# A change to a kernel

A Trainium2 kernel in Tile for eight cores. Each change is traced through the code before it is run; then its result is given, and at the end why.

## The inputs

From the reference program:

~~~python
kernel_name = 'mk_vit_tower_postln_d1_tok_img512_r4_294afb'
~~~

The reference program's inputs, by name, type and shape, before any split over the cores:

~~~text
x: bfloat16 [64, 3, 224, 224]
L0_tok_conv_w: bfloat16 [128, 3, 16, 16]
L0_tok_conv_b: bfloat16 [128]
L0_tok_cls_token: bfloat16 [1, 1, 128]
L0_tok_pos_emb: bfloat16 [1, 197, 128]
L0_tok_ln_f: bfloat16 [128]
L0_tok_ln1_0: bfloat16 [128]
L0_tok_qkv_0: bfloat16 [384, 128]
L0_tok_wo_0: bfloat16 [128, 128]
L0_tok_ln2_0: bfloat16 [128]
L0_tok_gate_0: bfloat16 [344, 128]
L0_tok_up_0: bfloat16 [344, 128]
L0_tok_down_0: bfloat16 [128, 344]
L0_tok_ln1_1: bfloat16 [128]
L0_tok_qkv_1: bfloat16 [384, 128]
L0_tok_wo_1: bfloat16 [128, 128]
L0_tok_ln2_1: bfloat16 [128]
L0_tok_gate_1: bfloat16 [344, 128]
L0_tok_up_1: bfloat16 [344, 128]
L0_tok_down_1: bfloat16 [128, 344]
L0_attn_Wq: bfloat16 [8, 16]
L0_attn_Wk: bfloat16 [8, 16]
L0_attn_Wv: bfloat16 [8, 16, 16]
L0_attn_Wm: bfloat16 [128, 128]
L0_ffn_ln_g: bfloat16 [128]
L0_ffn_ln_b: bfloat16 [128]
L0_ffn_w_r: bfloat16 [8, 128]
L0_ffn_b_r: bfloat16 [8]
L0_ffn_W1: bfloat16 [8, 128, 512]
L0_ffn_b1: bfloat16 [8, 512]
L0_ffn_W2: bfloat16 [8, 512, 128]
L0_ffn_b2: bfloat16 [8, 128]
~~~

## The kernel

This version passes the check below.

~~~python
import ml_dtypes
import numpy as np
import concourse.bass as bass
from concourse import mybir
F32 = mybir.dt.float32
BF = mybir.dt.bfloat16
ALU = mybir.AluOpType
ACTF = mybir.ActivationFunctionType
AX = mybir.AxisListType
NPAIR = 4
T = 198
TP = 2 * T
TH = T // 2
FT = [(0, 128), (128, 128), (256, 88)]
def input_shard_spec():
    return {"x": (("core_a", "core_b", "hbm"), None, None, None)}
def _bf(a):
    return np.asarray(a, np.float32).astype(ml_dtypes.bfloat16)
def _consts():
    p = np.arange(128)
    h, r = p // 16, p % 16
    bd = (h[:, None] == h[None, :]).astype(np.float32)
    rq = 0.5 * np.isin(r, [0, 1, 2, 7, 8, 9, 3, 4]).astype(np.float32)
    rk = 0.5 * np.isin(r, [0, 1, 2, 7, 8, 9, 5, 6]).astype(np.float32)
    m = np.arange(128)
    pad = [((p[:, None] == 64 * g + 16 * (m // 32)[None] + (m % 32)[None]) & ((m % 32) < 16)[None]).astype(np.float32) for g in range(2)]
    sel = (p[:, None] == 32 * np.arange(4)[None] + 16).astype(np.float32)
    cb = np.concatenate([np.eye(128), np.ones((128, 128)), bd, bd * rq[None], bd * rk[None], *pad, sel], 1)
    cf = np.zeros((128, 16), np.float32)
    cf[:, 0] = (p >= 58) & (p < 127)
    cf[:, 1] = np.isin(r, [0, 1, 2, 7, 8, 9])
    cf[:, 2] = np.where(np.isin(r, [3, 4, 5, 6]), -1.0, 0)
    cf[:, 3] = np.where(np.isin(r, [2, 9, 4]), -1.0, 0)
    cf[:, 4] = np.where(np.isin(r, [1, 8, 6]), -1.0, 0)
    cf[:, 5] = np.isin(r, [5, 6])
    for i in range(2):
        cf[:, 6 + 2 * i] = h % 2 == i
        cf[:, 7 + 2 * i] = np.isin(r, [3, 4]) & (h % 2 == i)
    cf = np.concatenate([cf, np.eye(128), np.full((128, 4), -0.5), 2 * np.eye(128)], 1).astype(np.float32)
    return _bf(cb), cf
class K:
    def __init__(self, tc, ins, outs):
        self.tc, self.nc, self.outs = tc, tc.nc, [o[:] for o in outs]
        self.ins = {k: v[:] for k, v in ins.items()}
    def setup(self):
        nc, ins = self.nc, self.ins
        W = self.W
        cb, cf = _consts()
        self.cb = W.tile([128, 900], BF, name="cb")
        self.cf = W.tile([128, 276], F32, name="cf")
        nc.sync.dma_start(out=self.cb[:], in_=nc.inline_tensor(cb, "kc_cb")[:])
        self.ident = self.cb[:, 0:128]
        self.ones = self.cb[:, 128:256]
        self.bd = self.cb[:, 256:384]
        self.pad = [self.cb[:, 640:768], self.cb[:, 768:896]]
        self.sel = self.cb[:, 896:900]
        self.identf = self.cf[:, 16:144]
        self.nhalf = self.cf[:, 144:148]
        self.ident2 = self.cf[:, 148:276]
        cw2 = self.sb([128, 16, 2, 64], BF, "hid", 3)
        nc.vector.memset(cw2[:].rearrange("p a b c -> p (a b c)"), 0.0)
        vec = W.tile([48, 128], BF, name="vecraw")
        nc.gpsimd.memset(vec[:], 0.0)
        self.xt = {}
        cw = self.sb([128, 768], BF, "cwraw", 1)
        nc.scalar.dma_start(out=cw[:], in_=ins["L0_tok_conv_w"].rearrange("d c p q -> d (c p q)"))
        self.load_x(0)
        nc.sync.dma_start(out=self.cf[:], in_=nc.inline_tensor(cf, "kc_cf")[:])
        for i, n in enumerate(["L0_tok_conv_b", "L0_tok_cls_token", "L0_tok_ln1_0", "L0_tok_ln2_0"]):
            src = ins[n][0] if n == "L0_tok_cls_token" else ins[n].rearrange("(o d) -> o d", o=1)
            nc.scalar.dma_start(out=vec[i : i + 1, :], in_=src)
        pe = self.sb([128, 2, 128], BF, "peraw", 1)
        nc.scalar.dma_start(out=pe[:, 0], in_=ins["L0_tok_pos_emb"][0, 0:128])
        nc.scalar.dma_start(out=pe[0:69, 1], in_=ins["L0_tok_pos_emb"][0, 128:197])
        self.raw0 = self.load_layer(0, nc.scalar)
        self.load_x(1)
        for j in range(2):
            nc.vector.tensor_copy(cw2[:, :, j, 0:48], cw[:].rearrange("d (k q) -> d q k", q=16))
        self.cw = W.tile([128, 16, 128], BF, name="cwT")
        for g in range(2):
            ps = self.pm([128, 1024], BF)
            for i in range(8):
                nc.tensor.transpose(ps[:, 128 * i : 128 * i + 128], cw2[:, 8 * g + i].rearrange("d a b -> d (a b)"), self.ident)
            dst = self.cw[:, 8 * g : 8 * g + 8].rearrange("p a b -> p (a b)")
            nc.vector.tensor_copy(dst, ps[:])
        self.vec = W.tile([128, 48], F32, name="vec")
        self.load_vec(vec[0:16], slice(0, 4))
        ps = self.pm([128, 1024], BF)
        nc.tensor.transpose(ps[:, 0:128], pe[:, 0], self.ident)
        nc.tensor.transpose(ps[:, 128:197], pe[0:69, 1], self.ident[0:69, 0:69])
        self.pos = W.tile([128, T], F32, name="pos")
        nc.vector.tensor_scalar(self.pos[:, 1:197], ps[:, 1:197], self.vec[:, 0:1], None, ALU.add)
        nc.vector.tensor_scalar(self.pos[:, 0:1], ps[:, 0:1], self.vec[:, 1:2], None, ALU.add)
        nc.vector.tensor_copy(self.pos[:, 197:198], self.pos[:, 0:1])
        self.va = []
        for i in range(6):
            t = W.tile([128, 2, 8, 32], BF, name=f"va{i}")
            nc.vector.memset(t[:, 0, :, 16:32], 1.0)
            nc.vector.tensor_copy(t[:, 1, :, 16:32], self.cf[:, 0:1].unsqueeze(2).to_broadcast([128, 8, 16]))
            self.va.append(t)
        self.nva = 0
        self.rc = W.tile([128, 24, 16], BF, name="rcall")
        self.nrc = 0
        self.cm = None
        self.m4 = W.tile([128, 2], F32, name="m4")
        nc.vector.memset(self.m4[:], 1.0)
        nc.vector.tensor_copy(self.m4[:, 1:2], self.cf[:, 0:1])
    def load_vec(self, raw, rows):
        ps = self.pm([128, 1024], BF)
        n = raw.shape[0]
        self.nc.tensor.transpose(ps[:, 0:n], raw, self.ident[0:n, 0:n])
        self.nc.vector.tensor_copy(self.vec[:, rows], ps[:, rows.start % 16 : rows.start % 16 + rows.stop - rows.start])
    def setup_late(self):
        nc, ins, W = self.nc, self.ins, self.W
        vec = W.tile([48, 128], BF, name="vecraw2")
        nc.gpsimd.memset(vec[:], 0.0)
        for i, n in enumerate(["L0_tok_ln1_1", "L0_tok_ln2_1", "L0_ffn_ln_g", "L0_ffn_ln_b", "L0_attn_Wq", "L0_attn_Wk"]):
            src = ins[n].rearrange("h d -> (h d)") if "attn" in n else ins[n]
            nc.sync.dma_start(out=vec[i : i + 1, :], in_=src.rearrange("(o d) -> o d", o=1))
        nc.sync.dma_start(out=vec[16:48, :], in_=ins["L0_ffn_b1"].rearrange("e (f d) -> (e f) d", d=128))
        raw1 = self.load_layer(1, nc.sync)
        wv = W.tile([128, 16], BF, name="wvraw")
        nc.sync.dma_start(out=wv[:], in_=ins["L0_attn_Wv"].rearrange("h d e -> (h d) e"))
        wm = W.tile([128, 128], BF, name="wmraw")
        nc.sync.dma_start(out=wm[:], in_=ins["L0_attn_Wm"])
        nc.sync.dma_start(out=vec[6:7, :], in_=ins["L0_tok_ln_f"].rearrange("(o d) -> o d", o=1))
        return vec, raw1, wv, wm
    def setup_late2(self, vec, raw1, wv, wm):
        nc, W = self.nc, self.W
        ps = self.pm([128, 1024], BF)
        nc.tensor.transpose(ps[:, 0:48], vec[:], self.ident[0:48, 0:48])
        nc.vector.tensor_copy(self.vec[:, 4:11], ps[:, 0:7])
        self.lnd = W.tile([128, 128], F32, name="lnd")
        nc.gpsimd.tensor_scalar(self.lnd[:], self.identf, self.vec[:, 10:11], 1.0, ALU.mult, ALU.mult)
        nc.vector.tensor_copy(self.vec[:, 16:48], ps[:, 16:48])
        yield
        yield from self.layer_weights_gen(1, raw1)
        yield
        self.awv = W.tile([128, 128], BF, name="awv")
        nc.gpsimd.tensor_tensor(
            self.awv[:].rearrange("p (h e) -> p h e", e=16),
            self.bd.rearrange("p (h e) -> p h e", e=16),
            wv[:].unsqueeze(1).to_broadcast([128, 8, 16]),
            ALU.mult,
        )
        aqk = W.tile([128, 2, 128], BF, name="aqk")
        self.awq, self.awk = aqk[:, 0], aqk[:, 1]
        nc.gpsimd.tensor_scalar(self.awq, self.cb[:, 384:512], self.vec[:, 8:9], None, ALU.mult)
        nc.gpsimd.tensor_scalar(self.awk, self.cb[:, 512:640], self.vec[:, 9:10], None, ALU.mult)
        self.awm = W.tile([128, 2, 128], BF, name="awm")
        self.pad_heads(self.awm, wm[:])
    def setup_experts(self):
        nc, ins, W = self.nc, self.ins, self.W
        self.w1 = W.tile([128, 8, 512], BF, name="w1")
        nc.sync.dma_start(out=self.w1[:], in_=ins["L0_ffn_W1"].rearrange("e d f -> d e f"))
        self.w2 = W.tile([128, 8, 4, 128], BF, name="w2")
        nc.sync.dma_start(out=self.w2[:], in_=ins["L0_ffn_W2"].rearrange("e (t f) d -> f e t d", f=128))
        wr = W.tile([8, 128], BF, name="wrraw")
        nc.sync.dma_start(out=wr[:], in_=ins["L0_ffn_w_r"])
        ps = self.pm([128, 1024], BF)
        nc.tensor.transpose(ps[:, 0:8], wr[:], self.ident[0:8, 0:8])
        self.wr = W.tile([128, 8], BF, name="wr")
        nc.vector.tensor_copy(self.wr[:], ps[:, 0:8])
        self.br = W.tile([128, 8], BF, name="br")
        nc.sync.dma_start(out=self.br[:], in_=ins["L0_ffn_b_r"].partition_broadcast(128))
        self.b2 = W.tile([8, 128], BF, name="b2")
        nc.sync.dma_start(out=self.b2[:], in_=ins["L0_ffn_b2"])
    def load_x(self, pr):
        nc, ins = self.nc, self.ins
        t = self.sb([128, 14, 224], BF, "hid", 3)
        self.xt[pr] = t
        for j in range(2):
            for c in range(3):
                eng = (nc.sync, nc.scalar, nc.gpsimd)[(c + j) % 3] if pr == 0 else nc.sync
                eng.dma_start(
                    out=t[64 * j + 16 * c : 64 * j + 16 * c + 16],
                    in_=ins["x"][2 * pr + j, c].rearrange("(h p) w -> p h w", p=16),
                )
    def load_x_at(self, i):
        t = self.sb([128, 14, 224], BF, "hid", 3)
        self.xt[0] = t
        for j in range(2):
            for c in range(3):
                self.nc.sync.dma_start(
                    out=t[64 * j + 16 * c : 64 * j + 16 * c + 16],
                    in_=self.ins["x"][bass.ds(2 * i + j, 1), c].rearrange("o (h p) w -> p (o h) w", p=16),
                )
    def load_layer(self, l, eng):
        ins = self.ins
        q = self.sb([128, 3, 128], BF, "qkvraw", 1)
        eng.dma_start(out=q[:], in_=ins[f"L0_tok_qkv_{l}"].rearrange("(a p) d -> p a d", p=128))
        wo = self.sb([128, 128], BF, "woraw", 1)
        eng.dma_start(out=wo[:], in_=ins[f"L0_tok_wo_{l}"])
        gu = self.sb([128, 2, 3, 128], BF, "guraw", 1)
        for i, n in enumerate(["gate", "up"]):
            w = ins[f"L0_tok_{n}_{l}"]
            eng.dma_start(out=gu[:, i, 0:2], in_=w[0:256].rearrange("(a p) d -> p a d", p=128))
            eng.dma_start(out=gu[0:88, i, 2], in_=w[256:344])
        dn = self.sb([128, 344], BF, "dnraw", 1)
        eng.dma_start(out=dn[:], in_=ins[f"L0_tok_down_{l}"])
        return q, wo, gu, dn
    def layer_weights_gen(self, l, raw):
        nc, W = self.nc, self.W
        q, wo, gu, dn = raw
        ln1 = self.vec[:, 2 + 2 * l : 3 + 2 * l]
        ln2 = self.vec[:, 3 + 2 * l : 4 + 2 * l]
        r = {}
        r["q"] = W.tile([128, 128], BF, name=f"wq{l}")
        r["v"] = W.tile([128, 128], BF, name=f"wv{l}")
        r["ke"] = W.tile([128, 128], BF, name=f"wke{l}")
        r["ko"] = W.tile([128, 128], BF, name=f"wko{l}")
        r["o"] = W.tile([128, 2, 128], BF, name=f"wo{l}")
        wot = self.sb([128, 128], BF, "wot", 1)
        r["d"] = W.tile([128, 3, 128], BF, name=f"wd{l}")
        r["gu"] = W.tile([128, 2, 344], BF, name=f"wgu{l}")
        self.wl.append(r)
        def scaled(out, in_, sc):
            if l == 0:
                nc.scalar.activation(out, in_, ACTF.Copy, scale=sc)
            else:
                nc.vector.tensor_scalar(out, in_, sc, None, ALU.mult)
        for n in ("ke", "ko"):
            nc.vector.memset(r[n][:], 0.0)
        ps = self.pm([128, 1024], BF)
        for i in range(3):
            nc.tensor.transpose(ps[:, 128 * i : 128 * i + 128], q[:, i], self.ident)
        nc.vector.tensor_scalar(r["q"][:], ps[:, 0:128], ln1, None, ALU.mult)
        nc.vector.tensor_scalar(r["v"][:], ps[:, 256:384], ln1, None, ALU.mult)
        for n, o in (("ke", 0), ("ko", 1)):
            nc.vector.tensor_scalar(
                r[n][:].rearrange("p (h d) -> p h d", d=16)[:, o::2, :],
                ps[:, 128:256].rearrange("p (h d) -> p h d", d=16)[:, o::2, :],
                ln1, None, ALU.mult,
            )
        yield
        ps = self.pm([128, 1024], BF)
        nc.tensor.transpose(ps[:, 384:512], wo[:], self.ident)
        for i in range(3):
            w = FT[i][1]
            nc.tensor.transpose(ps[0:w, 512 + 128 * i : 640 + 128 * i], dn[:, FT[i][0] : FT[i][0] + w], self.ident)
        nc.vector.tensor_copy(wot[:], ps[:, 384:512])
        for i in range(3):
            w = FT[i][1]
            scaled(r["d"][0:w, i], ps[0:w, 512 + 128 * i : 640 + 128 * i], 0.5)
        yield
        self.pad_heads(r["o"], wot[:])
        ps = self.pm([128, 1024], BF)
        for i in range(2):
            for a in range(3):
                w = FT[a][1]
                nc.tensor.transpose(ps[:, 384 * i + 128 * a : 384 * i + 128 * a + w], gu[0:w, i, a], self.ident[0:w, 0:w])
        for i in range(2):
            scaled(r["gu"][:, i], ps[:, 384 * i : 384 * i + 344], ln2)
    def pad_heads(self, dst, w):
        ps = self.pm([128, 512], F32)
        for g in range(2):
            self.nc.tensor.matmul(ps[:, 128 * g : 128 * g + 128], lhsT=self.pad[g], rhs=w, start=True, stop=True)
        self.nc.vector.tensor_copy(dst[:].rearrange("p a b -> p (a b)"), ps[:, 0:256])
    def pm(self, shape, dt):
        return self.P.tile(shape, dt, tag="m", name="pm")
    def sb(self, shape, dt, tag, bufs=2):
        return self.S.tile(shape, dt, tag=tag, name=tag, bufs=bufs)
    @staticmethod
    def tok(i):
        o = (i // 2) * T + (i % 2) * 70
        return slice(o, o + 128)
    @staticmethod
    def tok2(i):
        o = (i // 2) * T + (i % 2) * TH
        return slice(o, o + TH)
    def embed(self, pr):
        nc = self.nc
        xs = [self.sb([128, T], F32, f"x{2 * pr + j}", 1) for j in range(2)]
        xt = self.xt[pr][:].rearrange("p h (w q) -> p h w q", q=16)
        ps = [self.pm([128, 512], F32) for _ in range(2)]
        for q in range(16):
            for j in range(2):
                sl = slice(64 * j, 64 * j + 48)
                nc.tensor.matmul(ps[j][:, 0:196], lhsT=self.cw[sl, q], rhs=xt[sl, :, :, q], start=(q == 0), stop=(q == 15))
        yield 9
        for j in range(2):
            nc.vector.tensor_tensor(xs[j][:, 1:197], ps[j][:, 0:196], self.pos[:, 1:197], ALU.add)
            nc.vector.tensor_copy(xs[j][:, 0:198:197], self.pos[:, 0:198:197])
            self.xs[2 * pr + j] = xs[j]
            self.sq[2 * pr + j] = self.square(xs[j], nc.vector)
    def square(self, x, eng=None):
        sq = self.sb([128, T], BF, "sq", 6)
        (eng or self.nc.gpsimd).tensor_tensor(sq[:], x[:], x[:], ALU.mult)
        return sq
    def shared(self):
        if self.cm is None:
            self.cm = self.pm([128, 512], F32)
        return self.cm
    def rms_cols(self, sq, split=False, o=456, dt=F32):
        nc = self.nc
        cm = self.shared()
        ms = cm[:, o : o + 2]
        n = TH if split else 128
        for i in range(2):
            lhsT = sq[:, i:T:2] if split else sq[:, self.tok(i)]
            nc.tensor.matmul(ms[0:n, i : i + 1], lhsT=lhsT, rhs=self.ones[:, 0:1], start=True, stop=True)
        yield 1.3
        ve = self.sb([128, 2], F32, "ve", 8)
        nc.vector.tensor_scalar(ve[0:n], ms[0:n], 1.0 / 128, 1e-6, ALU.mult, ALU.add)
        r = self.sb([128, 2], dt, "rr" if dt == F32 else "rb", 8)
        with nc.allow_low_precision(reason="the scale feeds a bf16 product"):
            nc.gpsimd.tensor_tensor(r[0:n], ve[0:n], self.nhalf[0:n, 0:2], ALU.pow)
        return r
    def norm_a(self, sq, o=456):
        return self.rms_cols(sq, o=o, dt=BF)
    def norm_b(self, x, r):
        nc = self.nc
        bc = self.shared()[:, 256:454]
        for i, (t0, t1) in enumerate(((0, 128), (128, 198))):
            nc.tensor.matmul(
                bc[:, t0:t1], lhsT=r[:, i : i + 1].to_broadcast([128, 128]), rhs=self.ident[:, 128 - (t1 - t0) : 128], start=True, stop=True
            )
        yield 1.5
        h = self.sb([128, T], BF, "h", 6)
        nc.vector.tensor_tensor(h[:], x[:], bc, ALU.mult)
        return h
    def vmm(self, hT, wv, ps):
        for i in range(2):
            self.nc.tensor.matmul(ps[:, 256 + 128 * i : 384 + 128 * i], lhsT=hT[:, self.tok(i)], rhs=wv, start=True, stop=True)
    def vaug(self, ps):
        va = self.va[self.nva % 6]
        self.nva += 1
        self.nc.vector.tensor_tensor(
            va[:, :, :, 0:16],
            ps[:, 256:512].rearrange("p (a h d) -> p a h d", a=2, d=16),
            self.m4[:].unsqueeze(2).unsqueeze(3).to_broadcast([128, 2, 8, 16]),
            ALU.mult,
        )
        return va
    def scores(self, k, q, scale):
        nc = self.nc
        st = [self.P.tile([128, 2, 512], F32, tag="s", name="s", bufs=2) for _ in range(2)]
        for j in range(2):
            for g in range(4):
                sl = slice(32 * g, 32 * g + 32)
                nc.tensor.matmul(st[g // 2][:, g % 2, T * j : T * j + T], lhsT=k[sl, self.tok(j)], rhs=q[sl, 0:T], start=True, stop=True)
        ps = []
        for s in st:
            p = self.sb([128, 2, TP], BF, "p", 8)
            nc.scalar.activation(p[:], s[:, :, 0:TP], ACTF.Exp, scale=scale)
            ps.append(p)
        return ps
    def scores_max(self, k, q, scale):
        nc = self.nc
        ps = [self.sb([128, 2, TP], BF, "p", 8) for _ in range(2)]
        for g in range(4):
            sl = slice(32 * g, 32 * g + 32)
            for i in range(2):
                s = self.P.tile([128, 2, 512], F32, tag="s", name="s", bufs=2)[:, 0, 0:T]
                nc.tensor.matmul(s, lhsT=q[sl, self.tok(i)], rhs=k[sl, 0:T], start=True, stop=True)
                mx = self.sb([128, 2], F32, "ve", 8)
                nc.vector.tensor_reduce(mx[:, 0:1], s, AX.X, ALU.max)
                nc.vector.tensor_scalar(mx[:, 1:2], mx[:, 0:1], -scale, None, ALU.mult)
                e = self.sb([128, T], BF, "h", 6)
                nc.scalar.activation(e[:], s, ACTF.Exp, scale=scale, bias=mx[:, 1:2])
                tp = self.pm([128, 1024], BF)
                for j in range(2):
                    nc.tensor.transpose(tp[:, 128 * j : 128 * j + 128], e[:, self.tok(j)], self.ident)
                for j in range(2):
                    if i == 0:
                        dst, src = slice(T * j, T * j + 128), slice(128 * j, 128 * j + 128)
                    else:
                        dst, src = slice(T * j + 128, T * j + T), slice(128 * j + 58, 128 * j + 128)
                    nc.vector.tensor_copy(ps[g // 2][:, g % 2, dst], tp[:, src])
        return ps
    def pv(self, pt, va, on_act):
        nc = self.nc
        o = self.P.tile([128, 512], F32, tag="o", name="o", bufs=1)
        for g in range(2):
            for j in range(2):
                for c in range(4):
                    h = 4 * g + c
                    nc.tensor.matmul(
                        o[32 * c : 32 * c + 32, T * g : T * g + T],
                        lhsT=va[:, j, h, :],
                        rhs=pt[h % 2][h // 4][:, h // 2 % 2, T * j : T * j + T],
                        start=(j == 0), stop=(j == 1),
                    )
        raw = self.sb([128, TP], BF, "raw", 3)
        if on_act:
            nc.scalar.copy(raw[:], o[:, 0:TP])
        else:
            nc.vector.tensor_copy(raw[:], o[:, 0:TP])
        yield 5
        for i in range(2):
            for g in range(2):
                nc.tensor.matmul(
                    o[:, 400 + 8 * i + 4 * g : 404 + 8 * i + 4 * g],
                    lhsT=raw[:, T * g + 70 * i : T * g + 70 * i + 128], rhs=self.sel, start=True, stop=True,
                )
        rc = self.rc[:, self.nrc]
        self.nrc += 1
        with nc.allow_low_precision(reason="softmax scale feeds a bf16 matmul"):
            nc.vector.reciprocal(rc, o[:, 400:416])
        return o, raw, rc
    def pv_scale(self, o, raw, rc):
        nc = self.nc
        for g in range(2):
            for i, (t0, t1) in enumerate(((0, 128), (128, 198))):
                for c in range(4):
                    nc.tensor.matmul(
                        o[32 * c : 32 * c + 32, T * g + t0 : T * g + t1],
                        lhsT=rc[:, 8 * i + 4 * g + c : 8 * i + 4 * g + c + 1].to_broadcast([128, 32]),
                        rhs=self.ident[:, 128 - (t1 - t0) : 128],
                        start=True, stop=True,
                    )
        oT = self.sb([128, 2, T], BF, "oT", 4)
        nc.vector.tensor_tensor(oT[:].rearrange("p a t -> p (a t)"), raw[:], o[:, 0:TP], ALU.mult)
        return oT
    def qke(self, h, w):
        nc = self.nc
        ps = self.pm([128, 512], F32)
        nc.tensor.matmul(ps[:, 0:T], lhsT=w["q"][:], rhs=h[:], start=True, stop=True)
        nc.tensor.matmul(ps[:, T:TP], lhsT=w["ke"][:], rhs=h[:], start=True, stop=True)
        qk = self.sb([128, TP], BF, "q", 6)
        nc.scalar.copy(qk[:], ps[:, 0:TP])
        return qk
    def kov(self, h, w):
        nc = self.nc
        ps = self.pm([128, 512], F32)
        nc.tensor.matmul(ps[:, 0:T], lhsT=w["ko"][:], rhs=h[:], start=True, stop=True)
        self.vmm(h, w["v"][:], ps)
        ko = self.sb([128, T], BF, "ko", 6)
        nc.scalar.copy(ko[:], ps[:, 0:T])
        return ko, self.vaug(ps)
    def wo(self, x, w, oT):
        nc = self.nc
        ps = self.shared()
        for g in range(2):
            nc.tensor.matmul(ps[:, 0:T], lhsT=w["o"][:, g], rhs=oT[:, g], start=(g == 0), stop=(g == 1))
        yield 1.4
        nc.vector.tensor_tensor(x[:], x[:], ps[:, 0:T], ALU.add)
        return self.square(x)
    def glu1(self, w, h):
        nc = self.nc
        a = self.sb([128, 3, T], BF, "a", 4)
        pg = self.pm([128, 512], F32)
        for i in range(2):
            nc.tensor.matmul(pg[:, T * i : T * i + T], lhsT=w["gu"][:, 0, FT[i][0] : FT[i][0] + 128], rhs=h[:], start=True, stop=True)
        th = self.sb([128, TP], BF, "th", 3)
        nc.scalar.activation(th[:], pg[:, 0:TP], ACTF.Tanh, scale=0.5)
        t1 = self.sb([128, TP], BF, "t1", 3)
        nc.vector.scalar_tensor_tensor(t1[:], th[:], 1.0, pg[:, 0:TP], ALU.add, ALU.mult)
        yield 5
        pu = self.pm([128, 512], F32)
        for i in range(2):
            nc.tensor.matmul(pu[:, T * i : T * i + T], lhsT=w["gu"][:, 1, FT[i][0] : FT[i][0] + 128], rhs=h[:], start=True, stop=True)
        nc.vector.tensor_tensor(a[:, 0:2].rearrange("p a t -> p (a t)"), t1[:], pu[:, 0:TP], ALU.mult)
        return a
    def glu2(self, w, h, a):
        nc = self.nc
        pg = self.pm([128, 512], F32)
        for i in range(2):
            nc.tensor.matmul(pg[0:88, T * i : T * i + T], lhsT=w["gu"][:, i, 256:344], rhs=h[:], start=True, stop=True)
        th = self.sb([128, TP], BF, "th", 3)
        nc.scalar.activation(th[0:88, 0:T], pg[0:88, 0:T], ACTF.Tanh, scale=0.5)
        t1 = self.sb([128, TP], BF, "t1", 3)
        nc.vector.scalar_tensor_tensor(t1[0:88, 0:T], th[0:88, 0:T], 1.0, pg[0:88, 0:T], ALU.add, ALU.mult)
        nc.vector.tensor_tensor(a[0:88, 2], t1[0:88, 0:T], pg[0:88, T:TP], ALU.mult)
    def down(self, x, w, a):
        nc = self.nc
        ps = self.shared()
        for i, (f0, fw) in enumerate(FT):
            nc.tensor.matmul(ps[:, 0:T], lhsT=w["d"][0:fw, i], rhs=a[0:fw, i], start=(i == 0), stop=(i == 2))
        yield 1.4
        nc.vector.tensor_tensor(x[:], x[:], ps[:, 0:T], ALU.add)
        return self.square(x)
    def ln_stats(self, x4, n):
        nc = self.nc
        mv = self.sb([128, 4, 2], F32, "mv", 6)
        st = self.sb([128, 4, 6], F32, "st", 4)
        for i in range(n):
            nc.vector.bn_stats(st[0:TH, i], x4[:, i])
        for i in range(n):
            nc.vector.bn_aggr(mv[0:TH, i], st[0:TH, i])
        ve = self.sb([128, 4], F32, "ve", 8)
        nc.vector.tensor_scalar(ve[0:TH, 0:n].unsqueeze(2), mv[0:TH, 0:n, 1:2], 1e-5, None, ALU.add)
        r = self.sb([128, 4], F32, "lr", 8)
        nc.gpsimd.tensor_tensor(r[0:TH, 0:n], ve[0:TH, 0:n], self.nhalf[0:TH, 0:n], ALU.pow)
        return mv[0:TH], r[0:TH]
    def neg_mean(self, mv, r, n):
        nm = self.sb([128, 4], F32, "nm", 6)[0:TH]
        self.nc.vector.scalar_tensor_tensor(nm[:, 0:n].unsqueeze(2), mv[:, 0:n, 0:1], -1.0, r[:, 0:n].unsqueeze(2), ALU.mult, ALU.mult)
        return nm
    def trans2(self, x2):
        tp = self.pm([128, 1024], BF)[:, 0:200].rearrange("p (a t) -> p a t", a=2)
        for i in range(2):
            self.nc.tensor.transpose(tp[:, i, 0:TH], x2[:, i], self.ident[0:TH, 0:TH])
        return tp[:, :, 0:TH]
    def pre2a(self, sq):
        return (yield from self.rms_cols(sq, True))
    def pre2b(self, x, r):
        nc = self.nc
        ps = self.pm([128, 512], F32)
        for i in range(2):
            nc.tensor.matmul(ps[0:TH, 128 * i : 128 * i + 128], lhsT=x[:, i:T:2], rhs=self.lnd[:], start=True, stop=True)
        h0 = self.sb([128, 2, 128], F32, "h0", 9)[0:TH]
        for i in range(2):
            nc.scalar.activation(h0[:, i], ps[0:TH, 128 * i : 128 * i + 128], ACTF.Copy, scale=r[0:TH, i : i + 1])
        yield 6
        return h0, *self.ln_stats(h0, 2)
    def pre2c(self, h0, mv, rs):
        nc = self.nc
        nm = self.neg_mean(mv, rs, 2)
        xn = self.sb([128, 2, 128], BF, "xn", 4)[0:TH]
        for i in range(2):
            nc.gpsimd.tensor_scalar(xn[:, i], h0[:, i], rs[:, i : i + 1], nm[:, i : i + 1], ALU.mult, ALU.add)
        return xn
    def pre2d(self, xn):
        tp = self.trans2(xn)
        xT = self.sb([128, T], BF, "h", 6)
        self.nc.scalar.copy(xT[:].rearrange("p (a t) -> p a t", a=2), tp)
        return xT
    def pre2e(self, xT):
        nc = self.nc
        cf = self.cf
        ps = self.pm([128, 512], F32)
        nc.tensor.matmul(ps[:, 0:T], lhsT=self.awq, rhs=xT[:], start=True, stop=True)
        nc.tensor.matmul(ps[:, T:TP], lhsT=self.awk, rhs=xT[:], start=True, stop=True)
        w = self.sb([128, TP], F32, "qw", 2)
        nc.scalar.activation(w[:], ps[:, 0:TP], ACTF.Identity, scale=cf[:, 2:3], bias=cf[:, 1:2])
        v = self.sb([128, TP], F32, "qv", 2)
        nc.vector.tensor_tensor(v[:], w[:], ps[:, 0:TP], ALU.mult)
        hi = self.sb([128, TP], BF, "qhi", 2)
        nc.vector.tensor_copy(hi[:], v[:])
        yield 6
        pv = self.pm([128, 512], F32)
        self.vmm(xT, self.awv[:], pv)
        return hi, v, self.vaug(pv)
    def pre2f(self, hi, v, va):
        nc = self.nc
        cf = self.cf
        qk = self.sb([128, TP], BF, "q", 6)
        qf = self.sb([128, T], BF, "qf", 2)
        kf = self.sb([128, T], BF, "kf", 2)
        ko = self.sb([128, T], BF, "ko", 6)
        nc.vector.scalar_tensor_tensor(kf[:], hi[:, T:TP], cf[:, 4:5], v[:, T:TP], ALU.mult, ALU.add)
        nc.vector.scalar_tensor_tensor(qf[:], hi[:, 0:T], cf[:, 3:4], v[:, 0:T], ALU.mult, ALU.add)
        nc.vector.tensor_scalar(qk[:, 0:T], qf[:], cf[:, 5:6], None, ALU.add)
        nc.scalar.activation(qk[:, T:TP], kf[:], ACTF.Identity, scale=cf[:, 6:7], bias=cf[:, 7:8])
        nc.gpsimd.tensor_scalar(ko[:], kf[:], cf[:, 8:9], cf[:, 9:10], ALU.mult, ALU.add)
        return qk, ko, va
    def post2a(self, im, h0, oT):
        nc = self.nc
        pr, j = divmod(im, 2)
        if j == 0:
            self.h1[pr] = self.sb([128, 4, 128], F32, f"h1_{pr}", 1)[0:TH]
            self.hh[pr] = self.sb([128, TP], BF, f"hh{pr}", 1)
        ps = self.shared()
        for i in range(2):
            for g in range(2):
                nc.tensor.matmul(ps[0:TH, 128 * i : 128 * i + 128], lhsT=oT[:, g, self.tok2(i)], rhs=self.awm[:, g], start=(g == 0), stop=(g == 1))
        yield 1.4
        u = self.sb([128, 2, 128], F32, "u", 4)[0:TH]
        nc.vector.scalar_tensor_tensor(
            u.rearrange("p a b -> p (a b)"), h0.rearrange("p a b -> p (a b)"), 2.0, ps[0:TH, 0:256], ALU.mult, ALU.add
        )
        return u, *self.ln_stats(u, 2)
    def post2b(self, im, u, mv, r1):
        nc = self.nc
        pr, j = divmod(im, 2)
        h1 = self.h1[pr]
        nm = self.neg_mean(mv, r1, 2)
        for i in range(2):
            nc.gpsimd.tensor_scalar(h1[:, 2 * j + i], u[:, i], r1[:, i : i + 1], nm[:, i : i + 1], ALU.mult, ALU.add)
        t = self.sb([128, 2], F32, "t4", 4)[0:TH]
        nc.vector.tensor_tensor(t, r1[:, 0:2], r1[:, 0:2], ALU.mult)
        nc.vector.tensor_tensor(t.unsqueeze(2), t.unsqueeze(2), mv[:, 0:2, 1:2], ALU.mult)
        nc.vector.tensor_scalar(t, t, 1e-5, None, ALU.add)
        r2 = self.sb([128, 4], F32, "lr", 8)[0:TH]
        nc.gpsimd.tensor_tensor(r2[:, 0:2], t, self.nhalf[0:TH, 0:2], ALU.pow)
        return r2
    def post2c(self, im, r2):
        nc = self.nc
        pr, j = divmod(im, 2)
        hn = self.sb([128, 2, 128], BF, "xn", 4)[0:TH]
        for i in range(2):
            nc.scalar.activation(hn[:, i], self.h1[pr][:, 2 * j + i], ACTF.Copy, scale=r2[:, i : i + 1])
        return hn
    def post2d(self, im, hn):
        pr, j = divmod(im, 2)
        tp = self.trans2(hn)
        hh = self.hh[pr][:, T * j : T * j + T].rearrange("p (a t) -> p a t", a=2)
        self.nc.vector.tensor_scalar(hh, tp, self.vec[:, 6:7], self.vec[:, 7:8], ALU.mult, ALU.add)
    def gates(self, pr, h1, hh):
        nc = self.nc
        ps = self.pm([128, 512], F32)[0:TH]
        for i in range(4):
            nc.tensor.matmul(ps[:, 8 * i : 8 * i + 8], lhsT=hh[:, self.tok2(i)], rhs=self.wr[:], start=True, stop=True)
        lg = self.sb([128, 4, 8], F32, "lg")[0:TH]
        nc.vector.tensor_tensor(
            lg, ps[:, 0:32].rearrange("p (a e) -> p a e", e=8), self.br[0:TH].unsqueeze(1).to_broadcast([TH, 4, 8]), ALU.add
        )
        mx = self.sb([128, 4, 8], F32, "mx")[0:TH]
        for i in range(4):
            nc.vector.max(mx[:, i], lg[:, i])
        sm = self.sb([128, 4], F32, "sm")[0:TH]
        nc.vector.tensor_tensor(sm.unsqueeze(2), mx[:, :, 0:1], mx[:, :, 1:2], ALU.add)
        df = self.sb([128, 4, 8], F32, "df")[0:TH]
        nc.vector.scalar_tensor_tensor(df, lg, 2.0, sm.unsqueeze(2).to_broadcast([TH, 4, 8]), ALU.mult, ALU.subtract)
        yield
        th = self.sb([128, 4, 8], F32, "gth")[0:TH]
        nc.scalar.activation(th, df, ACTF.Tanh, scale=0.5)
        mk = self.sb([128, 4, 8], F32, "mk")[0:TH]
        nc.vector.tensor_tensor(mk, lg, mx[:, :, 1:2].to_broadcast([TH, 4, 8]), ALU.is_ge)
        nc.vector.tensor_scalar(th, th, 0.5, 0.5, ALU.mult, ALU.add)
        gt = self.sb([128, 4, 32], BF, "gt", 2)[0:TH]
        nc.vector.memset(gt, 0.0)
        nc.vector.tensor_tensor(gt[:, :, 0:8], th, mk, ALU.mult)
        yield
        tp = self.pm([128, 1024], BF)
        nc.tensor.transpose(tp[:, 0:TH], gt.rearrange("p a b -> p (a b)"), self.ident[0:TH, 0:TH])
        gT = self.sb([128, 128], BF, "gT")
        nc.vector.tensor_copy(gT[:, 0:TH], tp[:, 0:TH])
        self.gd[pr] = self.D.tile([8, TP], BF, name=f"gd{pr}")
        for i in range(4):
            nc.sync.dma_start(out=self.gd[pr][:, self.tok2(i)], in_=gT[32 * i : 32 * i + 8, 0:TH])
    def experts(self, prs, tags):
        tc, nc = self.tc, self.nc
        nb = len(prs)
        gf = self.sb([8, 2, TP], BF, "gf", 2)
        gbc = []
        for b, pr in enumerate(prs):
            t = self.sb([128, 8, TP], BF, "hid", 3)
            nc.sync.dma_start(out=t[:], in_=self.gd[pr].partition_broadcast(128))
            nc.sync.dma_start(out=gf[:, b], in_=self.gd[pr][:])
            gbc.append(t)
        yield False
        acc, hq, pend = [], [], []
        def mult():
            hd, e, f = hq.pop(0)
            hg = self.sb([128, 2, TP], BF, "hg", 5)
            if nb == 1:
                nc.vector.tensor_tensor(hg[:], hd[:], gbc[0][:, e].unsqueeze(1).to_broadcast([128, 2, TP]), ALU.mult)
            else:
                for b in range(2):
                    nc.vector.tensor_tensor(hg[:, b], hd[:, b], gbc[b][:, e], ALU.mult)
            pend.append((hg, e, f))
        def w2():
            hg, e, f = pend.pop(0)
            if not acc:
                acc.extend(self.P.tile([128, 512], F32, tag=t, name=t, bufs=1 if t == "o" else None) for t in tags)
                if nb == 1:
                    for i in range(4):
                        nc.tensor.matmul(
                            acc[0][0:TH, 128 * i : 128 * i + 128], lhsT=gf[:, 0, self.tok2(i)], rhs=self.b2[:], start=(i == 0), stop=False
                        )
            elif nb == 1 and f == 0 and e >= 4:
                i = e - 4
                nc.tensor.matmul(
                    acc[0][0:TH, 128 * i : 128 * i + 128], lhsT=self.ident2[0:TH, 0:TH], rhs=self.h1[prs[0]][:, i], start=False, stop=False
                )
            for b in range(2):
                if nb == 1:
                    for i in range(4):
                        nc.tensor.matmul(
                            acc[0][0:TH, 128 * i : 128 * i + 128], lhsT=hg[:, b, self.tok2(i)], rhs=self.w2[:, e, f + b],
                            start=False, stop=(e == 7 and f + b == 3 and i == 3),
                        )
                else:
                    nc.tensor.matmul(acc[b][:, 0:TP], lhsT=self.w2[:, e, f], rhs=hg[:, b], start=(e == 0 and f == 0), stop=False)
        for e in range(8):
            for f in range(0, 4, 3 - nb):
                s = self.P.tile([128, 2, 512], F32, tag="s", name="s", bufs=2)
                hd = self.sb([128, 2, TP], BF, "p", 8)
                for b in range(2):
                    fb = f + b if nb == 1 else f
                    nc.tensor.matmul(
                        s[:, b, 0:TP], lhsT=self.w1[:, e, 128 * fb : 128 * fb + 128], rhs=self.hh[prs[b % nb]][:], start=True, stop=True
                    )
                if nb == 1:
                    for b in range(2):
                        nc.scalar.activation(hd[:, b], s[:, b, 0:TP], ACTF.Gelu, bias=self.vec[:, 16 + 4 * e + f + b : 17 + 4 * e + f + b])
                else:
                    nc.scalar.activation(hd[:], s[:, :, 0:TP], ACTF.Gelu, bias=self.vec[:, 16 + 4 * e + f : 17 + 4 * e + f])
                hq.append((hd, e, f))
                if not self.hold:
                    for _ in range(min(2, len(hq))):
                        mult()
                    for _ in range(min(2, max(len(pend) - 2, 0))):
                        w2()
                yield e == 7 and f + 3 - nb >= 4
        while hq:
            mult()
        while pend:
            w2()
            yield True
        us = []
        if nb == 1:
            with tc.manual_schedule(engines={mybir.EngineType.DVE, mybir.EngineType.PE}):
                for j in range(2):
                    u = acc[0][0:TH, 256 * j : 256 * j + 256].rearrange("p (a b) -> p a b", a=2)
                    us.append((prs[0], j, u, *self.ln_stats(u, 2)))
                for pr, j, u, mv, r in us:
                    y = self.y[pr][0:TH, 2 * j : 2 * j + 2] if pr < NPAIR - 1 else self.ylast[j][0:TH]
                    if j == 1:
                        nm = self.neg_mean(mv, r, 2)
                    for i in range(2):
                        if j == 0:
                            nc.vector.tensor_scalar(y[:, i], u[:, i], mv[:, i, 0:1], r[:, i : i + 1], ALU.subtract, ALU.mult)
                        else:
                            nc.scalar.activation(y[:, i], u[:, i], ACTF.Identity, scale=r[:, i : i + 1], bias=nm[:, i : i + 1])
                    self.done(pr, j)
            return
        else:
            for b in range(nb):
                nc.tensor.matmul(acc[b][:, 0:TP], lhsT=self.b2[:], rhs=gf[:, b], start=False, stop=True)
            at = []
            for b in range(nb):
                t = self.sb([128, TP], F32, "qw", 2)
                (nc.vector.tensor_copy if b == 0 else nc.scalar.copy)(t[:], acc[b][:, 0:TP])
                at.append(t)
            yield True
            for b in range(nb):
                ps = self.pm([128, 512], F32)
                for i in range(4):
                    nc.tensor.transpose(ps[0:TH, 128 * i : 128 * i + 128], at[b][:, self.tok2(i)], self.identf)
                u = self.sb([128, 4, 128], F32, "uf", 2)[0:TH]
                h1 = self.h1[prs[b]]
                nc.vector.scalar_tensor_tensor(
                    u.rearrange("p a b -> p (a b)"), h1.rearrange("p a b -> p (a b)"), 2.0, ps[0:TH, 0:512], ALU.mult, ALU.add
                )
                us.append((prs[b], u, *self.ln_stats(u, 4)))
                yield True
        for pr, u, mv, r in us:
            nm = self.neg_mean(mv, r, 4)
            y = self.y[pr][0:TH]
            for i in range(4):
                if i % 2 == 0:
                    nc.vector.tensor_scalar(y[:, i], u[:, i], mv[:, i, 0:1], r[:, i : i + 1], ALU.subtract, ALU.mult)
                else:
                    nc.scalar.activation(y[:, i], u[:, i], ACTF.Identity, scale=r[:, i : i + 1], bias=nm[:, i : i + 1])
            self.done(pr, 1)
            yield True
    def softmax_flag(self):
        nc = self.nc
        rc = self.rc[:].rearrange("p a b -> p (a b)")
        ok = self.sb([128, 384], BF, "ok", 1)
        nc.vector.tensor_scalar(ok[:], rc, 1e30, None, ALU.is_le)
        nc.vector.scalar_tensor_tensor(ok[:], rc, 1e-30, ok[:], ALU.is_ge, ALU.mult)
        mn = self.sb([128, 1], BF, "okm", 1)
        nc.vector.tensor_reduce(mn[:], ok[:], AX.X, ALU.min)
        ps = self.pm([128, 512], F32)
        nc.tensor.matmul(ps[0:16, 0:64], lhsT=mn[:].to_broadcast([128, 16]), rhs=self.ones[:, 0:64], start=True, stop=True)
        nc.vector.tensor_copy(self.fl[0:16], ps[0:16, 0:64])
    def send(self, cc, n):
        nc = self.nc
        p, j, every = self.sends[n]
        w = every.shape[2]
        y = self.y[p] if j is None else self.ylast[j]
        inc = cc.remote_dma_broadcast_einops(
            every[0:TH], y[0:TH].rearrange("p a b -> p (a b)"), remote_sem=cc.sems[n], repeat="R p f -> S p R f"
        )
        cc.wait_inc(cc.sems[n], inc, acquire=[every[0:TH]])
        ev = every[:].rearrange("p r (i d) -> p r i d", d=256)
        ov = self.outs[0].rearrange("(r q) t d -> q r (t d)", r=8)
        for i in range(w // 256):
            o = ov[2 * p + (j or 0) + i]
            for r0 in (0, 4):
                (nc.scalar if r0 and j is not None else nc.sync).dma_start(
                    out=o[r0 : r0 + 4, 0 : (T - 2) * 128].rearrange("r (t d) -> t r d", d=256),
                    in_=ev[0 : TH - 1, r0 : r0 + 4, i],
                )
            nc.sync.dma_start(
                out=o[:, (T - 2) * 128 : (T - 1) * 128].rearrange("r (t d) -> t r d", t=1), in_=ev[TH - 1 : TH, :, i, 0:128]
            )
    def run(self):
        tc, nc = self.tc, self.nc
        everyone = [list(range(8))]
        with (
            tc.sbuf_pool(name="W", bufs=1) as self.W,
            tc.sbuf_pool(name="S", bufs=2) as self.S,
            tc.tile_pool(name="P", bufs=3, space=_space("PSUM")) as self.P,
            tc.tile_pool(name="D", bufs=1, space=_space("DRAM")) as self.D,
        ):
            self.setup()
            self.y = [self.W.tile([128, 4, 128], BF, name=f"y{i}") for i in range(NPAIR - 1)]
            self.ylast = [self.W.tile([128, 2, 128], BF, name=f"ylast{j}") for j in range(2)]
            self.sends = [(i, None, self.W.tile([128, 8, 512], BF, name=f"every{i}")) for i in range(NPAIR - 1)]
            self.sends += [(NPAIR - 1, j, self.W.tile([128, 8, 256], BF, name=f"last{j}")) for j in range(2)]
            every = [e[2][:] for e in self.sends]
            self.fl = self.W.tile([16, 64], BF, name="fl")
            flags = self.W.tile([16, 8, 64], BF, name="flags")
            ex = self.pipeline()
            with tc.collective(replica_groups=everyone, shared_outs=[flags[:], *every], sems=NPAIR + 2) as cc:
                def done(p, j):
                    if p == NPAIR - 1:
                        self.send(cc, p + j)
                    elif j != 0:
                        self.send(cc, p)
                self.done = done
                with tc.manual_schedule(engines={mybir.EngineType.PE}):
                    self.softmax_flag()
                    inc = cc.remote_dma_broadcast_einops(flags[:], self.fl[:], remote_sem=cc.sems[NPAIR + 1], repeat="R p f -> S p R f")
                    cc.wait_inc(cc.sems[NPAIR + 1], inc, acquire=[flags[:]])
                    groups = [lambda: ex, lambda: self.experts((2,), ["m"]), lambda: self.experts((3,), ["o"])]
                    live = []
                    while live or groups:
                        if groups and (not live or live[-1][1]):
                            g = groups.pop(0)()
                            live.append([g, next(g)])
                            continue
                        for g in live[::-1]:
                            try:
                                g[1] = next(g[0])
                            except StopIteration:
                                live.remove(g)
            total = self.W.tile([1, 1], F32, name="total")
            nc.vector.tensor_reduce(total[:], flags[0:1, :, 0], AX.X, ALU.add)
            count = self.W.tile([1, 1], mybir.dt.int32, name="count")
            nc.vector.tensor_copy(count[:], total[:])
            rv = nc.values_load(count[:], min_val=0, max_val=1024)
            with tc.If(rv < 1024):
                self.fallback(every, everyone)
    def fallback(self, every, everyone):
        tc, nc = self.tc, self.nc
        yb = self.D.tile([NPAIR, TH, 512], BF, name="yb")
        with tc.For_i(0, NPAIR, 1) as i:
            self.load_x_at(i)
            self.drain(self.embed(0))
            self.nrc = 0
            for im in range(2):
                x = self.xs[im]
                for l in range(2):
                    w = self.wl[l]
                    self.cm = None
                    h = self.drain(self.norm_b(x, self.drain(self.norm_a(self.sq[im]))))
                    qk = self.qke(h, w)
                    ko, va = self.kov(h, w)
                    oT = self.attend(qk, ko, va, 0.25)
                    self.cm = None
                    self.sq[im] = self.drain(self.wo(x, w, oT))
                    self.cm = None
                    h = self.drain(self.norm_b(x, self.drain(self.norm_a(self.sq[im]))))
                    a = self.drain(self.glu1(w, h))
                    self.glu2(w, h, a)
                    self.cm = None
                    self.sq[im] = self.drain(self.down(x, w, a))
                self.cm = None
                u = self.drain(self.pre2b(x, self.drain(self.pre2a(self.sq[im]))))
                qk, ko, va = self.pre2f(*self.drain(self.pre2e(self.pre2d(self.pre2c(*u)))))
                oT = self.attend(qk, ko, va, 1.0)
                self.cm = None
                v = self.drain(self.post2a(im, u[0], oT))
                self.post2d(im, self.post2c(im, self.post2b(im, *v)))
            self.drain(self.gates(0, self.h1[0], self.hh[0]))
            self.done = lambda p, j: None
            self.drain(self.experts((0,), ["m"]))
            nc.sync.dma_start(out=yb[bass.ds(i, 1)].rearrange("o p f -> p (o f)"), in_=self.y[0][0:TH].rearrange("p a b -> p (a b)"))
        for p in range(NPAIR - 1):
            nc.sync.dma_start(out=self.y[p][0:TH].rearrange("p a b -> p (a b)"), in_=yb[p])
        for j in range(2):
            nc.sync.dma_start(out=self.ylast[j][0:TH].rearrange("p a b -> p (a b)"), in_=yb[NPAIR - 1, :, 256 * j : 256 * j + 256])
        with tc.collective(replica_groups=everyone, shared_outs=every, sems=NPAIR + 1) as cc:
            for n in range(NPAIR + 1):
                self.send(cc, n)
    def attend(self, qk, ko, va, scale):
        q = qk[:, 0:T]
        p = self.scores_max(qk[:, T:TP], q, scale), self.scores_max(ko[:], q, scale)
        return self.pv_scale(*self.drain(self.pv(p, va, True)))
    @staticmethod
    def drain(g):
        while True:
            try:
                next(g)
            except StopIteration as e:
                return e.value
    def pipeline(self):
        tc = self.tc
        self.wl = []
        self.xs, self.sq, self.h1, self.hh, self.gd = {}, {}, {}, {}, {}
        st = {}
        NI = 8
        def gen(f):
            def g(*args):
                r = f(*args)
                if hasattr(r, "__next__"):
                    yield from r
            return g
        sched = {}
        def at(h, pos, f, *args):
            sched.setdefault(h, []).append((pos, f, args))
        def emb(p):
            yield from self.embed(p)
            if p + 2 < NPAIR:
                self.load_x(p + 2)
        def late(k):
            if k == -1:
                if "w0" not in st:
                    st["w0"] = self.layer_weights_gen(0, self.raw0)
                next(st["w0"], None)
            elif k == 0:
                st["late"] = self.setup_late2(*self.setup_late())
            elif k == 1:
                next(st["late"], None)
            else:
                self.setup_experts()
        def exp(n):
            if "ex" not in st:
                st["ex"] = self.experts((0, 1), ["o", "m"])
                next(st["ex"])
            for _ in range(n):
                next(st["ex"])
                yield 6
        def norm_a(i, o=456):
            st["dg", i] = yield from self.norm_a(self.sq[i], o)
        def norm_b(i):
            st["h", i] = yield from self.norm_b(self.xs[i], st["dg", i])
        def qke(l, i):
            st["qk", l, i] = self.qke(st["h", i], self.wl[l])
        def kov(l, i):
            st["ko", l, i], st["va", l, i] = self.kov(st["h", i], self.wl[l])
        def s0(l, i):
            qk = st["qk", l, i]
            st["p0", i] = self.scores(qk[:, T:TP], qk[:, 0:T], 0.25 if l < 2 else 1.0)
        def s1(l, i):
            st["p1", i] = self.scores(st["ko", l, i][:], st["qk", l, i][:, 0:T], 0.25 if l < 2 else 1.0)
        def pv(l, i):
            st["o", i] = yield from self.pv((st["p0", i], st["p1", i]), st["va", l, i], True)
        def rb(i):
            st["oT", i] = self.pv_scale(*st["o", i])
        def wo(l, i):
            self.sq[i] = yield from self.wo(self.xs[i], self.wl[l], st["oT", i])
        def g1(l, i):
            st["a", i] = yield from self.glu1(self.wl[l], st["h", i])
        def g2(l, i):
            self.glu2(self.wl[l], st["h", i], st["a", i])
        def down(l, i):
            self.sq[i] = yield from self.down(self.xs[i], self.wl[l], st["a", i])
        def pre2a(i):
            st["r", i] = yield from self.pre2a(self.sq[i])
        def pre2b(i):
            st["u", i] = yield from self.pre2b(self.xs[i], st["r", i])
            st["h0", i] = st["u", i][0]
        def pre2c(i):
            st["xn", i] = self.pre2c(*st["u", i])
        def pre2d(i):
            st["xT", i] = self.pre2d(st["xn", i])
        def pre2e(i):
            st["hv", i] = yield from self.pre2e(st["xT", i])
        def pre2f(i):
            st["qk", 2, i], st["ko", 2, i], st["va", 2, i] = self.pre2f(*st["hv", i])
        def post2a(i):
            st["u", i] = yield from self.post2a(i, st["h0", i], st["oT", i])
        def post2b(i):
            st["r2", i] = self.post2b(i, *st["u", i])
        def post2c(i):
            st["hn", i] = self.post2c(i, st["r2", i])
        def post2d(i):
            self.post2d(i, st["hn", i])
        def gates(p, k):
            if k == 0:
                st["g", p] = self.gates(p, self.h1[p], self.hh[p])
            next(st["g", p], None)
        for i in range(NI):
            for l in range(3):
                h = 2 * (NI * l + i) + 2 * (l == 2)
                if l == 0:
                    if i % 2 == 0:
                        at(h - 4, 0.5, emb, i // 2)
                    if i < 2:
                        at(-4, 9.1 + i, norm_a, i, 456 + 2 * i)
                    else:
                        at(h - 4, 9.1, norm_a, i)
                    at(h - 3, 5, norm_b, i)
                    at(h - 2, 4, qke, 0, i)
                    at(h - 1, 4, kov, 0, i)
                at(h - 1, 4.5, s0, l, i)
                at(h, 4.5, s1, l, i)
                at(h + 2, 2, pv, l, i)
                at(h + 3, 2, rb, i)
                if l < 2:
                    at(h + 4, 1, wo, l, i)
                    at(h + 5, 1.2, norm_a, i)
                    at(h + 6, 1.1, norm_b, i)
                    at(h + 7, 3, g1, l, i)
                    at(h + 8, 3, g2, l, i)
                    at(h + 9, 2.2, down, l, i)
                if l == 0:
                    at(h + 10, 1.2, norm_a, i)
                    at(h + 11, 1.1, norm_b, i)
                    at(h + 12, 4, qke, 1, i)
                    at(h + 13, 4, kov, 1, i)
                elif l == 1:
                    at(h + 10, 1.2, pre2a, i)
                    at(h + 11, 3, pre2b, i)
                    at(h + 12, 3, pre2c, i)
                    at(h + 13, 3, pre2d, i)
                    at(h + 14, 4, pre2e, i)
                    at(h + 15, 1.6, pre2f, i)
                else:
                    at(h + 4, 1, post2a, i)
                    at(h + 5, 3, post2b, i)
                    at(h + 6, 3, post2c, i)
                    at(h + 7, 3, post2d, i)
                    if i % 2 == 1:
                        for k in range(3):
                            at(h + 8 + k, 5, gates, i // 2, k)
        at(-4, 0.6, late, -1)
        at(-1, 9, late, -1)
        at(1, 9, late, -1)
        at(2, 9, late, 0)
        for k in (6, 8, 14, 17, 24):
            at(k, 9, late, 1)
        at(14, 9, late, 2)
        for k in range(50, max(sched) + 1):
            at(k, 6, exp, 2 if k < 52 else 3)
        with tc.manual_schedule(engines={mybir.EngineType.PE}):
            for k in sorted(sched):
                n = 0
                self.cm = None
                self.hold = k < 53
                q = []
                for pos, f, a in sched[k]:
                    q.append((pos, n, gen(f)(*a)))
                    n += 1
                while q:
                    q.sort(key=lambda e: e[:2])
                    _, _, g = q.pop(0)
                    try:
                        pos = next(g)
                        q.append((pos, n, g))
                        n += 1
                    except StopIteration:
                        pass
        return st["ex"]
def _space(n):
    return getattr(bass.MemoryType, n)
def kernel(tc, ins, outs):
    K(tc, ins, outs).run()
~~~

## The check

Each version is built for the chip and then run in the instruction-level simulator with its race detector on. The run must end, and the outputs must be finite and agree with the reference within bounds. A version can fail by a data race, a semaphore race, a deadlock, NaN or inf, wrong values, a read of memory that it has not written, or a refusal by the build. The simulator fills memory that was never written with NaN and refuses most reads of bytes that still belong to an earlier tile. Tile gives a tile its slot at its first write; tiles of one tag take their slots in the order in which the code first writes them, while other ready work may be reordered; a deadlock over slots is found when the kernel is built.

## Change 1, to the kernel above

~~~diff
--- before.py
+++ after.py
@@ -1010,7 +1010,7 @@
         at(14, 9, late, 2)
         for k in range(50, max(sched) + 1):
             at(k, 6, exp, 2 if k < 52 else 3)
-        with tc.manual_schedule(engines={mybir.EngineType.PE}):
+        with tc.manual_schedule(engines={mybir.EngineType.PE, mybir.EngineType.DVE}):
             for k in sorted(sched):
                 n = 0
                 self.cm = None
~~~

### Trace

1. The diff has one hunk, in `pipeline()`: `tc.manual_schedule(engines={PE})` becomes `{PE, DVE}` around the `for k in sorted(sched)` loop. It touches no shape, bank, index, semaphore or tag. It fixes the VectorE issue order to the written order for every instruction traced in that loop, as was already the case for TensorE.

2. Does a fixed order alone make a data cycle? No. Each instruction's data producers come earlier in the written order, so RAW, WAR and WAW edges point backwards. Only a slot wait can point forwards: a first write needs the release of an older tile, and some accessors of that tile may be written later. The tags must be checked for this.

3. Tag "p" has 8 slots. `s0` at h-1 and `s1` at h make two tiles each, and `pv` at h+2, pos 2, reads all four before the next `s1` at pos 4.5. At most 6 are live. From step 50, `hold = k < 53` collects 2+2+3 = 7 `hd` tiles. Step 53 adds the eighth and then calls `mult()`. Eight fit, so this closes.

4. Tags "hg", "h", "q", "sq", "t1".
   - `pend` holds at most 4 against 5 `hg` slots.
   - `q` lives from h+12 to h+16 with one new tile per two steps, against 6.
   - `h` tiles live about two steps, with about three made per two steps, against 6.
   - `sq` gains about four per two steps at its peak, when `emb` adds two, against 6.
   - `t1` is read out at pos 5 of the same step, against 3.

   None of these needs a forward release.

5. Tag "m" is the PSUM tag with 3 slots (`tile_pool(name="P", bufs=3)`; "s" takes 4 banks, "o" 1, "m" 3, in total 8). Which tiles are held across a yield? `embed` takes two (`ps = [self.pm(...) for _ in range(2)]`), writes them, then does `yield 9`; the VectorE adds that read them are written at pos 9. `self.cm` is one tile for the whole step, reset only by `self.cm = None` at the step's start.

6. Step -4: `emb(0)` at 0.5 holds two slots and `late(-1)` at 0.6 takes the third, whose VectorE and ScalarE readers are written at once. The adds come at 9, and `norm_a` at 9.1 takes `cm` after them. No cycle.

7. Step 0: `emb(1)` holds two (i=2, h=4, h-4=0) and `qke(0,1)` (h=2, h-2=0) at pos 4 takes the third. `cm` is first needed at 9.1 by `norm_a(2)`. This closes as well.

8. Step 4 by hand. The entries are `emb(2)` at 0.5 (i=4, h=8), `wo(0,0)` at 1 (h=0, h+4), `pv(0,1)` at 2 (h=2, h+2), `qke(0,3)` at 4 (h=6, h-2), `s1(0,2)` at 4.5, and `norm_a(4)` at 9.1.
   - 0.5: TensorE writes `ps[0]`, `ps[1]`: 2 slots.
   - 1: `ps = self.shared()` creates `cm`: slot 3. At 1.4 VectorE adds into x. The tile stays unreleased, since `norm_a(4)` writes `cm[:, o : o + 2]` at 9.1.
   - 2: `pv` writes "o", ScalarE copies `raw`, `yield 5`.
   - 4: `qke` does `self.pm([128, 512], F32)` and its first matmul needs a fourth "m" slot.
   - 5: `pv` resumes with the `rhs=self.sel` matmuls on TensorE, then `nc.vector.reciprocal(rc, o[:, 400:416])`.
   - 9: `nc.vector.tensor_tensor(xs[j][:, 1:197], ps[j][:, 0:196], ...)`.

9. Who can free a slot for `qke`? Not `cm`, because its 9.1 matmuls follow `qke` in TensorE's fixed order. Only the embed tiles can, through their VectorE adds. Before the change those adds could be moved ahead of the reciprocal, since they need only the embed matmuls and `self.pos`, so the demand for four was met. After it, the adds stand behind the reciprocal on VectorE. The reciprocal needs the `sel` matmuls, which stand behind `qke` on TensorE, and `qke` waits for the adds. The cycle is qke matmul → embed adds → reciprocal → sel matmuls → qke matmul.

10. Could another way out exist? Tiles of older steps are no extra supply: the three slots are all occupied by step 4's own tiles. ScalarE and GpSimd hold no reader that would free one. `x4`/`x5` are fresh tags and `sq` has room, but with VectorE in written order nothing lets the adds pass the reciprocal. Step 8 (`emb(3)`) has the same pattern again.

11. No instruction, operand or byte of space changes, and the region has no `nc.any` call, which ordering VectorE could make the build refuse, so no legality or capacity fault precedes this. Tighter ordering adds no unordered access. The forecast is the slot cycle at step 4, found at build time as a deadlock, certain because both engines' orders are fixed.

Verdict before the run: it deadlocks (chance of passing: 4 in 100).

### Result

The version deadlocked.

~~~text
concourse.bass_interp.DeadlockException: Deadlock detected!
Tile pm_640 (needed by I-641, InstMatmult from kernel.py::418) is waiting for a slot of tag 'm' of pool 'P' (bufs=3); all of that tag's slots are held by pm_581, pm_582, pm_615.
If the tiles on a line above must be live at the same time, raise bufs= for their tag or give some of them another tag.
Core 0, ins I-642, InstMatmult from kernel.py::419 deadlocked waiting for instruction I-641, InstMatmult from kernel.py::418 to start in instruction I-642
Core 0, ins I-644, InstTensorCopy from kernel.py::421 deadlocked waiting for instruction I-641, InstMatmult from kernel.py::418 to complete in instruction I-644
Core 0, ins I-644, InstTensorCopy from kernel.py::421 deadlocked waiting for instruction I-642, InstMatmult from kernel.py::419 to complete in instruction I-644
Core 0, ins I-647, InstMatmult from kernel.py::341 deadlocked waiting for instruction I-642, InstMatmult from kernel.py::419 to start in instruction I-647
Core 0, ins I-648, InstMatmult from kernel.py::341 deadlocked waiting for instruction I-647, InstMatmult from kernel.py::341 to start in instruction I-648
Core 0, ins I-649, InstMatmult from kernel.py::341 deadlocked waiting for instruction I-648, InstMatmult from kernel.py::341 to start in instruction I-649
Core 0, ins I-651, InstMatmult from kernel.py::341 deadlocked waiting for instruction I-648, InstMatmult from concourse/kernel
~~~

## Trying a fix

Step 9 found this fault: pm_640, first written by `qke` at line 418, is the fourth tile; pm_581 and pm_582 are likely the embed pair, pm_615 `cm`. A repair can place the embed adds before position 3, ahead of other "m" allocations; `yield 9` decides that for every `emb`.

~~~diff
--- before.py
+++ after.py
@@ -278,5 +278,5 @@
                 sl = slice(64 * j, 64 * j + 48)
                 nc.tensor.matmul(ps[j][:, 0:196], lhsT=self.cw[sl, q], rhs=xt[sl, :, :, q], start=(q == 0), stop=(q == 15))
-        yield 9
+        yield 2.5
         for j in range(2):
             nc.vector.tensor_tensor(xs[j][:, 1:197], ps[j][:, 0:196], self.pos[:, 1:197], ALU.add)
~~~

At steps 0, 4 and 8 the embed adds now precede `qke` and the reciprocal, so the two embed tiles plus `cm` fill three "m" slots and two are free again before position 3. At step -4, `late` uses the third slot only briefly. The squares start earlier, yet "sq" stays near four of six. Counts for p, h, q, h0 and hid also close in written order. A miscounted tag elsewhere under the fixed VectorE order is the remaining risk. Chance of passing: 90 in 100.

The patched version passed the check.

The pass confirms that `yield 2.5` cures the fault for the check with VectorE still in written order; it was not run on a chip. The adds give up their place behind the reciprocal. "ahead of other "m" allocations" is false: `wo` takes `cm` at 1. Step 4 only needs the adds ahead of the reciprocal at position 5; `glu2` at step 8 sets 3, because its own VectorE readers need its matmuls. At step 0 no reciprocal exists, and `cm` comes at 9.1, after both releases.

## Why change 1 failed

The rule that decides the case is printed with the check and in the message: a tile's first write waits for a free slot of its tag. In the passing kernel `yield 9` was the same, but VectorE was free to run the ready adds before `nc.vector.reciprocal(rc, o[:, 400:416])`. The message prints the slot wait; the reciprocal's link comes from the code.

On a chip. The build stops while the instructions are being ordered, so no program exists and nothing reaches a chip.

The trace in hindsight. Steps 8 and 9 decided it. Step 6 is false in a detail: for the first `late(-1)` it speaks of "VectorE and ScalarE readers". Up to its first `yield`, `layer_weights_gen` reads that PSUM tile only with `nc.vector.tensor_scalar`; the ScalarE path in `scaled` starts after it. The closure there stands. Step 10's "same pattern again" at step 8 holds for the demand for a fourth slot, but there `glu2` at pos 3 would be the fourth user of tag 'm', ahead of `qke`; the failing version stopped at step 4, so this was not seen in a run. The patched version passes steps 4 and 8 alike. Step 5's list leaves out the second `acc` tile of `experts((0, 1), ["o", "m"])`, which holds an "m" slot across yields from step 53 on; no `emb` runs that late, so the finding at step 4 stands. Recounted and right: 7 `hd` tiles held before step 53, at most 6 live "p" tiles from `scores`, at most 4 in `pend`, and 8 PSUM banks.

To carry over. When a second engine is put into written order, list for each tag the tiles held across a yield. Then check whether the reader that frees them now stands behind an instruction that needs the waiting first write, or anything after it, on the other fixed engine.
